# Tail of the two-layer recurrence: last-step residual add moved to the Vector engine, final output chunk stored one step at a time

A Trainium2 kernel in raw Bass, reviewed for correctness before it was run.

## The reference

~~~python
import numpy as np
import jax
import jax.numpy as jnp
def _softmax(x, axis=-1):
    return jax.nn.softmax(x, axis=axis)
def _gelu(x):
    return jax.nn.gelu(x, approximate=True)
def _silu(x):
    return jax.nn.silu(x)
def _sigmoid(x):
    return jax.nn.sigmoid(x)
def _layernorm(x, axis=-1, eps=1e-05):
    m = jnp.mean(x, axis=axis, keepdims=True)
    v = jnp.var(x, axis=axis, keepdims=True)
    return (x - m) / jnp.sqrt(v + eps)
def _scatter_add(tgt, idx, src, axis=0):
    return tgt.at[idx].add(src)
def _segment_sum(src, seg, n):
    return jax.ops.segment_sum(src, seg, n)
kernel_name = 'mk_cond_resid_d2_seqx_r2_6e4bb0'
def setup_inputs(seed: int=0):
    np.random.seed(seed)
    _w = jnp.asarray
    def _rec_inputs():
        import jax
        import jax.numpy as jnp
        _rk = jax.random.key(seed)
        x = -1.528e-05 + 0.9999 * jax.random.normal(jax.random.fold_in(_rk, 1), (128, 128, 512), jnp.float32)
        _lenS = 128 - jax.random.randint(jax.random.fold_in(_rk, 7), (128,), 0, max(1, 128 // 4) + 1, jnp.int32)
        _lenS2 = 128 - jax.random.randint(jax.random.fold_in(_rk, 8), (128,), 0, max(1, 128 // 4) + 1, jnp.int32)
        cond_1024 = -0.00608245 + 1.00131 * jax.random.normal(jax.random.fold_in(_rk, 11), (128, 512), jnp.float32)
        return (x, cond_1024)
    x, cond_1024 = _rec_inputs()
    def _L0_cond_setup():
        import jax, jax.numpy as jnp
        import numpy as np
        LATENT = 512
        key = jax.random.key(seed)
        k1, k2, k3, k4 = jax.random.split(key, 4)
        B, T, D = (64, 256, LATENT)
        h_t = jax.random.normal(k1, (B, D), dtype=jnp.float32)
        z = jax.random.normal(k2, (B, T, D), dtype=jnp.float32)
        bound = 1.0 / np.sqrt(2 * D)
        W = jax.random.uniform(k3, (D, 2 * D), minval=-bound, maxval=bound, dtype=jnp.float32)
        b = jax.random.uniform(k4, (D,), minval=-bound, maxval=bound, dtype=jnp.float32)
        alpha = jnp.full((D,), 0.1, dtype=jnp.float32)
        return {'h_t': h_t, 'z': z, 'W': W, 'b': b, 'alpha': alpha}
    _L0_cond_all = _L0_cond_setup()
    _L0_cond_in = {k: v for k, v in _L0_cond_all.items() if k in ('W', 'b', 'alpha')}
    del _L0_cond_all
    def _L1_cond_setup():
        import jax, jax.numpy as jnp
        import numpy as np
        N, T, D, H = (64, 256, 512, 512)
        key = jax.random.key(seed)
        k1, k2, k3, k4 = jax.random.split(key, 4)
        x = jax.random.normal(k1, (N, T, D), dtype=jnp.float32)
        h0 = jax.random.normal(k2, (N, H), dtype=jnp.float32)
        Wx = jax.random.normal(k3, (D, H), dtype=jnp.float32) / jnp.sqrt(jnp.float32(D))
        Wh = jax.random.normal(k4, (H, H), dtype=jnp.float32) / jnp.sqrt(jnp.float32(H))
        b = jnp.zeros((H,), dtype=jnp.float32)
        return {'x': x, 'h0': h0, 'Wx': Wx, 'Wh': Wh, 'b': b}
    _L1_cond_all = _L1_cond_setup()
    _L1_cond_in = {k: v for k, v in _L1_cond_all.items() if k in ('Wx', 'Wh', 'b')}
    del _L1_cond_all
    return {'x': x, 'cond_1024': cond_1024, 'L0_cond_W': _L0_cond_in['W'], 'L0_cond_b': _L0_cond_in['b'], 'L0_cond_alpha': _L0_cond_in['alpha'], 'L1_cond_Wx': _L1_cond_in['Wx'], 'L1_cond_Wh': _L1_cond_in['Wh'], 'L1_cond_b': _L1_cond_in['b']}
def reference(x, cond_1024, L0_cond_W, L0_cond_b, L0_cond_alpha, L1_cond_Wx, L1_cond_Wh, L1_cond_b):
    import jax
    import jax.numpy as jnp
    def _L0_cond_ref(h_t, z, W, b, alpha):
        import jax, jax.numpy as jnp
        import numpy as np
        LATENT = 512
        D = h_t.shape[-1]
        Wh = W[:, :D]
        Wz = W[:, D:]
        leak = 1.0 - alpha
        def step(h, z_t):
            gate = jax.nn.sigmoid(h @ Wh.T + z_t @ Wz.T + b)
            h_new = jnp.tanh(h * leak + gate * z_t)
            return (h_new, h_new)
        _, hs = jax.lax.scan(step, h_t, jnp.swapaxes(z, 0, 1))
        return jnp.swapaxes(hs, 0, 1)
    def _L1_cond_ref(x, h0, Wx, Wh, b):
        import jax, jax.numpy as jnp
        import numpy as np
        N, T, D, H = (64, 256, 512, 512)
        xw = jnp.einsum('ntd,dh->nth', x, Wx) + b
        def step(prev_h, xw_t):
            next_h = jnp.tanh(xw_t + prev_h @ Wh)
            return (next_h, next_h)
        _, hs = jax.lax.scan(step, h0, jnp.swapaxes(xw, 0, 1))
        return jnp.swapaxes(hs, 0, 1)
    x = x + _L0_cond_ref(cond_1024, x, L0_cond_W, L0_cond_b, L0_cond_alpha)
    x = x + _L1_cond_ref(x, cond_1024, L1_cond_Wx, L1_cond_Wh, L1_cond_b)
    return x
_drawn_inputs = setup_inputs
def setup_inputs(seed=0):
    import zlib
    import numpy as np
    out = dict(_drawn_inputs(seed))
    spreads = {'L0_cond_alpha': (0.10000000149011612, 0.6), 'L1_cond_b': (0.0, 0.1)}
    factors = {'L0_cond_b': 26.719}
    for name, (base, spread) in spreads.items():
        noise = np.random.default_rng([zlib.crc32(name.encode()), seed]).standard_normal(out[name].shape)
        drawn = base * np.exp(spread * noise) if base else spread * noise
        out[name] = jnp.asarray(drawn.astype(out[name].dtype))
    for name, factor in factors.items():
        out[name] = (out[name] * factor).astype(out[name].dtype)
    return out
~~~

## The kernel before

This version passed the check below.

~~~python
from contextlib import ExitStack
import concourse.bass as bass
from concourse import mybir
F32 = mybir.dt.float32
F32R = mybir.dt.float32r
ALU = mybir.AluOpType
ACT = mybir.ActivationFunctionType
P = 128
QUAD = 32
NQ = P // QUAD
CH = 2
RING = 2 * CH
DMA_INC = 16
def cond_recurrences(nc: bass.Bass, x, cond, W0, b0, alpha, Wx, Wh1, b1, out):
    B, T, D = x.shape
    K = D // P
    LOOPS = (T - 2) // RING
    CHUNKS = T // CH
    assert B == P and D == NQ * P and T % RING == 0
    with ExitStack() as ctx:
        def sb(name, shape, dt=F32):
            return ctx.enter_context(nc.sbuf_tensor(name, shape, dt))
        def bank(name):
            return ctx.enter_context(nc.psum_tensor(name, [P, D], F32))
        def sem(name):
            return ctx.enter_context(nc.semaphore(name))
        ident = sb("ident", [P, P])
        bias0 = sb("bias0", [P, D])
        bias1 = sb("bias1", [P, D])
        leak = sb("leak", [P, D])
        w0_rows = [sb(f"w0_rows_{n}", [P, K, D]) for n in ("wz", "wh0")]
        w1_raw = [sb(f"w1_raw_{n}", [P, K, D]) for n in ("wx", "wh1")]
        wz, wh0, wx, wh1 = [[sb(f"{n}_{part}", [P, K, D], F32R) for part in ("hi", "lo")]
                            for n in ("wz", "wh0", "wx", "wh1")]
        xs = sb("xs", [P, RING, D])
        xq = sb("xq", [P, 2, NQ, CH, P])
        h1q = sb("h1q", [P, D])
        outs = sb("outs", [P, RING, D])
        h_init = sb("h_init", [P, D])
        pre0 = sb("pre0", [P, D])
        gate = sb("gate", [P, D])
        gated = sb("gated", [P, D])
        leaked = sb("leaked", [P, D])
        arg0 = sb("arg0", [P, D])
        h0 = sb("h0", [P, 2, D])
        x1 = sb("x1", [P, 2, D])
        pre1 = sb("pre1", [P, D])
        h1 = sb("h1", [P, 2, D])
        xT = sb("xT", [P, 2, D])
        h1T = sb("h1T", [P, D])
        x1T = sb("x1T", [P, D])
        xT_hi, xT_lo = sb("xT_hi", [P, D], F32R), sb("xT_lo", [P, D], F32R)
        x1T_hi, x1T_lo = sb("x1T_hi", [P, D], F32R), sb("x1T_lo", [P, D], F32R)
        h0T_hi, h0T_lo = sb("h0T_hi", [P, D], F32R), sb("h0T_lo", [P, D], F32R)
        h1T_hi, h1T_lo = sb("h1T_hi", [P, D], F32R), sb("h1T_lo", [P, D], F32R)
        acc0 = [bank(f"acc0_{i}") for i in range(2)]
        acc1 = [bank(f"acc1_{i}") for i in range(2)]
        turn_h0 = bank("turn_h0")
        turn_w = [bank("turn_w"), *acc1]
        ident_zeroed, ident_ready = sem("ident_zeroed"), sem("ident_ready")
        vec_loaded = sem("vec_loaded")
        leak_ready = sem("leak_ready")
        cond_loaded = sem("cond_loaded")
        w_loaded = {n: sem(f"{n}_loaded") for n in ("wz", "wh0", "wx", "wh1")}
        w0_turned, w0_hi_made, w0_lo_made = sem("w0_turned"), sem("w0_hi_made"), sem("w0_lo_made")
        w1_hi_made, w1_lo_made = sem("w1_hi_made"), sem("w1_lo_made")
        x_loaded = [sem(f"x_loaded_{i}") for i in range(2)]
        xq_loaded = [sem(f"xq_loaded_{i}") for i in range(2)]
        stored = [sem(f"stored_{i}") for i in range(2)]
        x_turned = sem("x_turned")
        table_loaded = sem("table_loaded")
        first_input_done = sem("first_input_done")
        xT_hi_made, xT_lo_made = sem("xT_hi_made"), sem("xT_lo_made")
        acc0_done, pre0_made = sem("acc0_done"), sem("pre0_made")
        gate_made, gated_made, leaked_made = sem("gate_made"), sem("gated_made"), sem("leaked_made")
        arg0_made, h0_made = sem("arg0_made"), sem("h0_made")
        h0_turned = sem("h0_turned")
        h0T_hi_made, h0T_lo_made = sem("h0T_hi_made"), sem("h0T_lo_made")
        x1T_made, x1T_hi_made, x1T_lo_made = sem("x1T_made"), sem("x1T_hi_made"), sem("x1T_lo_made")
        x1_made = sem("x1_made")
        acc1_done, pre1_made, h1_made = sem("acc1_done"), sem("pre1_made"), sem("h1_made")
        h1_spread, h1_turned = sem("h1_spread"), sem("h1_turned")
        h1T_hi_made, h1T_lo_made = sem("h1T_hi_made"), sem("h1T_lo_made")
        out_made = sem("out_made")
        def slots(eng, slot, last):
            for s in range(RING + 1):
                slot(0, s)
            with eng.Fori(1, LOOPS) as q:
                for j in range(1, RING + 1):
                    slot(q, j)
            for s in range(LOOPS * RING + 1, last + 1):
                slot(0, s)
        def from_on(first, q, j):
            return not isinstance(q, int) or j >= first
        def before(end, q, j):
            return not isinstance(q, int) or j < end
        def in_quadrant(rows, q):
            return rows[..., q * P:(q + 1) * P]
        block = ctx.enter_context(nc.Block())
        @block.sync
        def _(sp):
            def load_w0(n, half):
                sp.dma_start(w0_rows[1 - half][:, :, :], W0[:, half * D:(half + 1) * D].rearrange(
                    "(j p) d -> p j d", p=P)).then_inc(w_loaded[n], DMA_INC)
            def load_x(first, parity):
                sp.dma_start(xs[:, parity * CH:(parity + 1) * CH, :],
                             x[:, bass.ds(first, CH), :]).then_inc(x_loaded[parity], DMA_INC)
            def load_xq(first, parity):
                for q in range(NQ):
                    sp.dma_start(xq[q * QUAD:(q + 1) * QUAD, parity].rearrange("b r t f -> b (r t) f"),
                                 in_quadrant(x[:, bass.ds(first, CH), :], q)).then_inc(xq_loaded[parity], DMA_INC)
            def store(first, parity):
                sp.dma_start(out[:, bass.ds(first, CH), :],
                             outs[:, parity * CH:(parity + 1) * CH, :]).then_inc(stored[parity], DMA_INC)
            def spread_h1(half):
                for q in range(NQ):
                    sp.dma_start(h1q[q * QUAD:(q + 1) * QUAD, :].rearrange("b (r f) -> b r f", r=NQ),
                                 in_quadrant(h1[:, half, :], q)).then_inc(h1_spread, DMA_INC)
            def held(step):
                return step if isinstance(step, int) else sp.snap(step)
            def slot(q, j):
                s = held(q * RING + j)
                after_s = held(q * RING + j + 1)
                load = j % CH == CH - 1 and before(T - 2 * CH, q, j)
                stores = from_on(1, q, j) and (j - 1) % CH == CH - 1
                if load:
                    load_from = held(q * RING + j + 1 + CH)
                if stores:
                    store_from = held(q * RING + j - CH)
                if load:
                    sp.wait_ge(x1_made, after_s)
                    load_x(load_from, j // CH % 2)
                    load_xq(load_from, j // CH % 2)
                if from_on(1, q, j) and before(T - 1, q, j):
                    sp.wait_ge(h1_made, s)
                    spread_h1((j - 1) % 2)
                if stores:
                    sp.wait_ge(out_made, s)
                    store(store_from, (j - 1) // CH % 2)
            load_w0("wz", 1)
            load_xq(0, 0)
            sp.dma_start(h_init[:, :], cond).then_inc(cond_loaded, DMA_INC)
            load_w0("wh0", 0)
            load_x(0, 0)
            for dst, src in ((leak, alpha), (bias0, b0), (bias1, b1)):
                sp.dma_start(dst[:, :], src.partition_broadcast(P)).then_inc(vec_loaded, DMA_INC)
            for n, dst, src in (("wx", w1_raw[0], Wx), ("wh1", w1_raw[1], Wh1)):
                sp.dma_start(dst[:, :, :], src.rearrange("(m c) n -> m c n", c=K)).then_inc(w_loaded[n], DMA_INC)
            load_xq(CH, 1)
            load_x(CH, 1)
            slots(sp, slot, T)
            for parity in range(2):
                sp.wait_ge(stored[parity], DMA_INC * (CHUNKS // 2))
        @block.tensor
        def _(pe):
            def turn(dst, src):
                for c in range(K):
                    mm = nc.tensor.transpose(dst[:, c * P:(c + 1) * P], src[:, c:D:K], ident[:, :])
                return mm
            def product(acc, left_hi, left_lo, w, opens, closes, lo_made, lo_count):
                for k in range(K):
                    for n, part in enumerate(w):
                        nc.tensor.matmul(acc[:, :], left_hi[:, k * P:(k + 1) * P], part[:, k, :],
                                         start=opens and k == 0 and n == 0, stop=False)
                pe.wait_ge(lo_made, lo_count)
                for k in range(K):
                    mm = nc.tensor.matmul(acc[:, :], left_lo[:, k * P:(k + 1) * P], w[0][:, k, :],
                                          start=False, stop=closes and k == K - 1)
                return mm
            def input0(q, j):
                pe.wait_ge(xT_hi_made, q * RING + j + 1)
                if from_on(2, q, j):
                    pe.wait_ge(pre0_made, q * RING + j - 1)
                return product(acc0[j % 2], xT_hi, xT_lo, wz, True, False, xT_lo_made, q * RING + j + 1)
            def slot(q, j):
                s = q * RING + j
                if before(T, q, j):
                    pe.wait_ge(h0T_hi_made, s + 1)
                    product(acc0[j % 2], h0T_hi, h0T_lo, wh0, False, True,
                            h0T_lo_made, s + 1).then_inc(acc0_done, 1)
                if from_on(1, q, j):
                    pe.wait_ge(x1T_hi_made, s)
                    if not from_on(2, q, j):
                        pe.wait_ge(w1_lo_made, K // 2)
                    if from_on(3, q, j):
                        pe.wait_ge(pre1_made, s - 2)
                    product(acc1[(j - 1) % 2], x1T_hi, x1T_lo, wx, True, False, x1T_lo_made, s)
                if before(T, q, j):
                    if before(T - 1, q, j):
                        input0(q, j + 1)
                    pe.wait_ge(h0_made, s + 1)
                    if from_on(1, q, j):
                        pe.wait_ge(x1T_made, s)
                    turn(turn_h0, h0[:, j % 2, :]).then_inc(h0_turned, 1)
                if not before(T, q, j):
                    pe.wait_ge(h1_made, s - 1)
                    pe.wait_ge(x1T_made, s)
                    turn(turn_h0, h1[:, j % 2, :]).then_inc(h1_turned, 1)
                if from_on(1, q, j):
                    if not from_on(2, q, j):
                        pe.wait_ge(w1_lo_made, K)
                    pe.wait_ge(h1T_hi_made, s)
                    product(acc1[(j - 1) % 2], h1T_hi, h1T_lo, wh1, False, True,
                            h1T_lo_made, s).then_inc(acc1_done, 1)
            pe.wait_ge(ident_ready, 1)
            for g in range(2 * K):
                if g == K:
                    pe.wait_ge(cond_loaded, DMA_INC)
                    turn(turn_h0, h_init).then_inc(h0_turned, 1)
                if g % K == 0:
                    pe.wait_ge(w_loaded["wh0" if g else "wz"], DMA_INC)
                if g == 2 * K - 1:
                    pe.wait_ge(w0_lo_made, K)
                    input0(0, 0).then_inc(first_input_done, 1)
                if g >= len(turn_w):
                    pe.wait_ge(w0_lo_made, g - len(turn_w) + 1)
                for jo in range(K):
                    mm = nc.tensor.transpose(turn_w[g % len(turn_w)][:, jo * P:(jo + 1) * P],
                                             w0_rows[g // K][:, jo, g % K:D:K], ident[:, :])
                mm.then_inc(w0_turned, 1)
            pe.wait_ge(w0_lo_made, 2 * K)
            slots(pe, slot, T)
        @block.scalar
        def _(act):
            def high_part(hi, whole, done):
                nc.scalar.activation(hi, whole, ACT.Copy).then_inc(done, 1)
            def high_x(q, j):
                act.wait_ge(x_turned, q * RING + j + 1)
                high_part(xT_hi[:, :], xT[:, j % 2, :], xT_hi_made)
            def high_w1(w, raw, n):
                act.wait_ge(w_loaded[n], DMA_INC)
                for k in range(0, K, 2):
                    high_part(w[0][:, k:k + 2, :], raw[:, k:k + 2, :], w1_hi_made)
            def slot(q, j):
                s = q * RING + j
                if before(T, q, j):
                    act.wait_ge(pre0_made, s + 1)
                    nc.scalar.activation(gate[:, :], pre0[:, :], ACT.Sigmoid).then_inc(gate_made, 1)
                    act.wait_ge(arg0_made, s + 1)
                    if from_on(2, q, j):
                        act.wait_ge(x1_made, s - 1)
                    nc.scalar.activation(h0[:, j % 2, :], arg0[:, :], ACT.Tanh).then_inc(h0_made, 1)
                if from_on(2, q, j):
                    act.wait_ge(h1_turned, s - 1)
                    high_part(h1T_hi[:, :], h1T[:, :] if before(T, q, j) else turn_h0[:, :], h1T_hi_made)
                if before(T, q, j):
                    act.wait_ge(h0_turned, s + 2)
                    high_part(h0T_hi[:, :], turn_h0[:, :], h0T_hi_made)
                    act.wait_ge(x1T_made, s + 1)
                    high_part(x1T_hi[:, :], x1T[:, :], x1T_hi_made)
                if not from_on(1, q, j):
                    high_w1(wh1, w1_raw[1], "wh1")
                if from_on(1, q, j):
                    act.wait_ge(pre1_made, s)
                    if from_on(3, q, j):
                        act.wait_ge(out_made, s - 2)
                        act.wait_ge(h1_spread, (s - 2) * NQ * DMA_INC)
                    nc.scalar.activation(h1[:, (j - 1) % 2, :], pre1[:, :], ACT.Tanh).then_inc(h1_made, 1)
                if before(T - 2, q, j):
                    high_x(q, j + 2)
            act.wait_ge(ident_ready, 1)
            nc.scalar.activation(gate[:, 0:1], ident[:, 0:1], ACT.Sigmoid).then_inc(table_loaded, 1)
            def high_w0(g):
                act.wait_ge(w0_turned, g + 1)
                high_part((wh0 if g // K else wz)[0][:, g % K, :], turn_w[g % len(turn_w)][:, :], w0_hi_made)
            for g in range(K):
                high_w0(g)
            high_x(0, 0)
            act.wait_ge(h0_turned, 1)
            high_part(h0T_hi[:, :], turn_h0[:, :], h0T_hi_made)
            high_part(h1T_hi[:, :], turn_h0[:, :], h1T_hi_made)
            for g in range(K, 2 * K):
                high_w0(g)
            act.wait_ge(first_input_done, 1)
            high_x(0, 1)
            high_w1(wx, w1_raw[0], "wx")
            slots(act, slot, T)
        @block.vector
        def _(dve):
            def low_part(lo, whole, hi, done):
                nc.vector.tensor_tensor(lo, whole, hi.bitcast(F32), ALU.subtract).then_inc(done, 1)
            def turn_quadrants(dst, src, done):
                nc.vector.transpose(dst.rearrange("p (c b r) -> p r c b", c=K, r=NQ),
                                    src.rearrange("p r (f c) -> p r c f", c=K)).then_inc(done, 1)
            def low_w1(w, raw, n, pairs):
                for i in pairs:
                    dve.wait_ge(w1_hi_made, n + i + 1)
                    low_part(w[1][:, 2 * i:2 * i + 2, :], raw[:, 2 * i:2 * i + 2, :], w[0][:, 2 * i:2 * i + 2, :],
                             w1_lo_made)
            def turn_x(q, j):
                if j % CH == 0:
                    dve.wait_ge(xq_loaded[j // CH % 2], (q + j // RING + 1) * NQ * DMA_INC)
                turn_quadrants(xT[:, j % 2, :], xq[:, j // CH % 2, :, j % CH, :], x_turned)
            def low_x(q, j):
                dve.wait_ge(xT_hi_made, q * RING + j + 1)
                low_part(xT_lo[:, :], xT[:, j % 2, :], xT_hi[:, :], xT_lo_made)
            def turn_h1(n):
                dve.wait_ge(h1_spread, n * NQ * DMA_INC)
                turn_quadrants(h1T[:, :], h1q[:, :].rearrange("p (r f) -> p r f", r=NQ), h1_turned)
            def low_h1(n, whole):
                dve.wait_ge(h1T_hi_made, n + 1)
                low_part(h1T_lo[:, :], whole, h1T_hi[:, :], h1T_lo_made)
            def slot(q, j):
                s = q * RING + j
                if before(T, q, j):
                    dve.wait_ge(acc0_done, s + 1)
                    nc.vector.tensor_tensor(pre0[:, :], acc0[j % 2][:, :], bias0[:, :],
                                            ALU.add).then_inc(pre0_made, 1)
                if from_on(1, q, j) and before(T - 1, q, j):
                    low_x(q, j + 1)
                if before(T, q, j):
                    dve.wait_ge(gate_made, s + 1)
                    if j % CH == 0:
                        dve.wait_ge(x_loaded[j // CH % 2], (q + j // RING + 1) * DMA_INC)
                    nc.vector.tensor_tensor(gated[:, :], gate[:, :], xs[:, j % RING, :],
                                            ALU.mult).then_inc(gated_made, 1)
                    dve.wait_ge(gated_made, s + 1)
                    dve.wait_ge(leaked_made, s + 1)
                    nc.vector.tensor_tensor(arg0[:, :], leaked[:, :], gated[:, :],
                                            ALU.add).then_inc(arg0_made, 1)
                if not from_on(1, q, j):
                    low_w1(wx, w1_raw[0], 0, range(1))
                if from_on(2, q, j):
                    if before(T, q, j):
                        turn_h1(s - 1)
                    low_h1(s - 1, h1T[:, :] if before(T, q, j) else turn_h0[:, :])
                if before(T, q, j):
                    dve.wait_ge(h0T_hi_made, s + 2)
                    low_part(h0T_lo[:, :], turn_h0[:, :], h0T_hi[:, :], h0T_lo_made)
                    nc.vector.tensor_tensor(x1T[:, :], turn_h0[:, :], xT[:, j % 2, :],
                                            ALU.add).then_inc(x1T_made, 1)
                if not from_on(1, q, j):
                    low_w1(wx, w1_raw[0], 0, range(1, K // 2))
                if from_on(1, q, j):
                    dve.wait_ge(acc1_done, s)
                    nc.vector.tensor_tensor(pre1[:, :], acc1[(j - 1) % 2][:, :], bias1[:, :],
                                            ALU.add).then_inc(pre1_made, 1)
                if before(T, q, j):
                    dve.wait_ge(x1T_hi_made, s + 1)
                    low_part(x1T_lo[:, :], x1T[:, :], x1T_hi[:, :], x1T_lo_made)
                if before(T - 2, q, j):
                    turn_x(q, j + 2)
                if not from_on(1, q, j):
                    low_w1(wh1, w1_raw[1], K // 2, range(K // 2))
            def low_w0(g):
                dve.wait_ge(w0_hi_made, g + 1)
                low_part((wh0 if g // K else wz)[1][:, g % K, :], turn_w[g % len(turn_w)][:, :],
                         (wh0 if g // K else wz)[0][:, g % K, :], w0_lo_made)
            for g in range(K):
                low_w0(g)
                if g == 1:
                    turn_x(0, 0)
            low_x(0, 0)
            turn_x(0, 1)
            dve.wait_ge(h1T_hi_made, 1)
            low_part(h0T_lo[:, :], turn_h0[:, :], h0T_hi[:, :], h0T_lo_made)
            low_part(h1T_lo[:, :], turn_h0[:, :], h1T_hi[:, :], h1T_lo_made)
            for g in range(K, 2 * K):
                low_w0(g)
            dve.wait_ge(vec_loaded, 3 * DMA_INC)
            nc.vector.tensor_scalar(leak[:, :], leak[:, :], -1.0, 1.0, ALU.mult, ALU.add).then_inc(leak_ready, 1)
            low_x(0, 1)
            slots(dve, slot, T)
        @block.gpsimd
        def _(pool):
            nc.gpsimd.memset(ident[:, :], 0.0).then_inc(ident_zeroed, 1)
            pool.wait_ge(ident_zeroed, 1)
            nc.gpsimd.affine_select(out=ident[:, :], in_=ident[:, :], compare_op=ALU.not_equal, fill=1.0,
                                    base=0, pattern=[[-1, P]], channel_multiplier=1).then_inc(ident_ready, 1)
            pool.wait_ge(cond_loaded, DMA_INC)
            pool.wait_ge(leak_ready, 1)
            nc.gpsimd.tensor_tensor(leaked[:, :], h_init[:, :], leak[:, :], ALU.mult).then_inc(leaked_made, 1)
            def slot(q, j):
                s = q * RING + j
                if before(T, q, j):
                    pool.wait_ge(h0_made, s + 1)
                    if j % CH == 0:
                        pool.wait_ge(x_loaded[j // CH % 2], (q + j // RING + 1) * DMA_INC)
                    if from_on(2, q, j):
                        pool.wait_ge(out_made, s - 1)
                    nc.gpsimd.tensor_tensor(x1[:, j % 2, :], xs[:, j % RING, :], h0[:, j % 2, :],
                                            ALU.add).then_inc(x1_made, 1)
                    if before(T - 1, q, j):
                        nc.gpsimd.tensor_tensor(leaked[:, :], h0[:, j % 2, :], leak[:, :],
                                                ALU.mult).then_inc(leaked_made, 1)
                if from_on(1, q, j):
                    m = j - 1
                    pool.wait_ge(h1_made, s)
                    pool.wait_ge(x1_made, s)
                    if m % CH == 0 and from_on(2 * CH, q, m):
                        pool.wait_ge(stored[m // CH % 2], (q + m // RING) * DMA_INC)
                    nc.gpsimd.tensor_tensor(outs[:, m % RING, :], x1[:, m % 2, :], h1[:, m % 2, :],
                                            ALU.add).then_inc(out_made, 1)
            slots(pool, slot, T)
_INS = ["x", "cond_1024", "L0_cond_W", "L0_cond_b", "L0_cond_alpha", "L1_cond_Wx", "L1_cond_Wh", "L1_cond_b"]
def kernel(**inputs):
    import numpy as _np
    import concourse.bacc as _bacc
    from concourse import mybir as _mybir
    from concourse.bass_utils import run_bass_kernel_spmd as _run
    nc = _bacc.Bacc("TRN2", target_bir_lowering=False, num_devices=1)
    arrays, args = {}, []
    for name in _INS:
        a = _np.ascontiguousarray(inputs[name])
        arrays[f"in_{name}_dram"] = a
        args.append(nc.dram_tensor(f"in_{name}_dram", a.shape, _mybir.dt.from_np(a.dtype),
                                   kind="ExternalInput").ap())
    args.append(nc.dram_tensor("out_dram", inputs["x"].shape, _mybir.dt.float32, kind="ExternalOutput").ap())
    cond_recurrences(nc, *args)
    r = _run(nc, [arrays], core_ids=[0])
    return r.results[0]["out_dram"]
~~~

## The change

The change shortens the serial tail after the last time step. The final chunk of two steps is stored as two single-step DMAs, so step 126 can leave while step 127 is still being computed. The last residual add moves from GpSimd to the Vector engine, which is idle by then and faster at a two-input add. GpSimd's slot sequence therefore ends one slot earlier, and the final waits count the extra store.

~~~diff
--- before.py
+++ after.py
@@ -111,8 +111,11 @@
                                  in_quadrant(x[:, bass.ds(first, CH), :], q)).then_inc(xq_loaded[parity], DMA_INC)
             def store(first, parity):
                 sp.dma_start(out[:, bass.ds(first, CH), :],
                              outs[:, parity * CH:(parity + 1) * CH, :]).then_inc(stored[parity], DMA_INC)
+            def store_step(step):
+                sp.dma_start(out[:, step:step + 1, :],
+                             outs[:, step % RING:step % RING + 1, :]).then_inc(stored[1], DMA_INC)
             def spread_h1(half):
                 for q in range(NQ):
                     sp.dma_start(h1q[q * QUAD:(q + 1) * QUAD, :].rearrange("b (r f) -> b r f", r=NQ),
                                  in_quadrant(h1[:, half, :], q)).then_inc(h1_spread, DMA_INC)
@@ -121,9 +124,9 @@
             def slot(q, j):
                 s = held(q * RING + j)
                 after_s = held(q * RING + j + 1)
                 load = j % CH == CH - 1 and before(T - 2 * CH, q, j)
-                stores = from_on(1, q, j) and (j - 1) % CH == CH - 1
+                stores = from_on(1, q, j) and before(T - CH + 1, q, j) and (j - 1) % CH == CH - 1
                 if load:
                     load_from = held(q * RING + j + 1 + CH)
                 if stores:
                     store_from = held(q * RING + j - CH)
@@ -136,8 +139,11 @@
                     spread_h1((j - 1) % 2)
                 if stores:
                     sp.wait_ge(out_made, s)
                     store(store_from, (j - 1) // CH % 2)
+                if not before(T - CH + 1, q, j):
+                    sp.wait_ge(out_made, s)
+                    store_step(s - 1)
             load_w0("wz", 1)
             load_xq(0, 0)
             sp.dma_start(h_init[:, :], cond).then_inc(cond_loaded, DMA_INC)
             load_w0("wh0", 0)
@@ -148,10 +154,10 @@
                 sp.dma_start(dst[:, :, :], src.rearrange("(m c) n -> m c n", c=K)).then_inc(w_loaded[n], DMA_INC)
             load_xq(CH, 1)
             load_x(CH, 1)
             slots(sp, slot, T)
-            for parity in range(2):
-                sp.wait_ge(stored[parity], DMA_INC * (CHUNKS // 2))
+            sp.wait_ge(stored[0], DMA_INC * (CHUNKS // 2))
+            sp.wait_ge(stored[1], DMA_INC * (CHUNKS // 2 - 1 + CH))
         @block.tensor
         def _(pe):
             def turn(dst, src):
                 for c in range(K):
@@ -341,8 +347,13 @@
                 if before(T - 2, q, j):
                     turn_x(q, j + 2)
                 if not from_on(1, q, j):
                     low_w1(wh1, w1_raw[1], K // 2, range(K // 2))
+                if not before(T, q, j):
+                    dve.wait_ge(x1_made, s)
+                    dve.wait_ge(h1_made, s)
+                    nc.vector.tensor_tensor(outs[:, (j - 1) % RING, :], x1[:, (j - 1) % 2, :],
+                                            h1[:, (j - 1) % 2, :], ALU.add).then_inc(out_made, 1)
             def low_w0(g):
                 dve.wait_ge(w0_hi_made, g + 1)
                 low_part((wh0 if g // K else wz)[1][:, g % K, :], turn_w[g % len(turn_w)][:, :],
                          (wh0 if g // K else wz)[0][:, g % K, :], w0_lo_made)
@@ -371,28 +382,27 @@
             pool.wait_ge(leak_ready, 1)
             nc.gpsimd.tensor_tensor(leaked[:, :], h_init[:, :], leak[:, :], ALU.mult).then_inc(leaked_made, 1)
             def slot(q, j):
                 s = q * RING + j
-                if before(T, q, j):
-                    pool.wait_ge(h0_made, s + 1)
-                    if j % CH == 0:
-                        pool.wait_ge(x_loaded[j // CH % 2], (q + j // RING + 1) * DMA_INC)
-                    if from_on(2, q, j):
-                        pool.wait_ge(out_made, s - 1)
-                    nc.gpsimd.tensor_tensor(x1[:, j % 2, :], xs[:, j % RING, :], h0[:, j % 2, :],
-                                            ALU.add).then_inc(x1_made, 1)
-                    if before(T - 1, q, j):
-                        nc.gpsimd.tensor_tensor(leaked[:, :], h0[:, j % 2, :], leak[:, :],
-                                                ALU.mult).then_inc(leaked_made, 1)
+                pool.wait_ge(h0_made, s + 1)
+                if j % CH == 0:
+                    pool.wait_ge(x_loaded[j // CH % 2], (q + j // RING + 1) * DMA_INC)
+                if from_on(2, q, j):
+                    pool.wait_ge(out_made, s - 1)
+                nc.gpsimd.tensor_tensor(x1[:, j % 2, :], xs[:, j % RING, :], h0[:, j % 2, :],
+                                        ALU.add).then_inc(x1_made, 1)
+                if before(T - 1, q, j):
+                    nc.gpsimd.tensor_tensor(leaked[:, :], h0[:, j % 2, :], leak[:, :],
+                                            ALU.mult).then_inc(leaked_made, 1)
                 if from_on(1, q, j):
                     m = j - 1
                     pool.wait_ge(h1_made, s)
                     pool.wait_ge(x1_made, s)
                     if m % CH == 0 and from_on(2 * CH, q, m):
                         pool.wait_ge(stored[m // CH % 2], (q + m // RING) * DMA_INC)
                     nc.gpsimd.tensor_tensor(outs[:, m % RING, :], x1[:, m % 2, :], h1[:, m % 2, :],
                                             ALU.add).then_inc(out_made, 1)
-            slots(pool, slot, T)
+            slots(pool, slot, T - 1)
 _INS = ["x", "cond_1024", "L0_cond_W", "L0_cond_b", "L0_cond_alpha", "L1_cond_Wx", "L1_cond_Wh", "L1_cond_b"]
 def kernel(**inputs):
     import numpy as _np
     import concourse.bacc as _bacc
~~~

## The check

The check is the build for the chip, then a run in the instruction-level simulator with its race detector on. The run must end, and the outputs must be finite and agree with the reference within bounds. The ways it can end:

A. it passes
B. a data race: two accesses to the same memory (SBUF, PSUM or DRAM) that nothing orders, a PSUM bank conflict among them
C. a semaphore race: a wait that different increments can meet, or an increment or clear that is not ordered with a wait and can change what the wait sees
D. deadlock or hang: instructions wait on each other for ever, whether the build finds the cycle, the simulator stops, or the run times out
E. NaN or inf turns up in an output or on the way
F. wrong values: finite, but they differ from the reference by more than the check allows
G. a read of memory that was never written or still holds another tile's data, or an access out of bounds
H. the build refuses the kernel: no space, an operand or instruction that the hardware rules do not allow, or a check of the builder such as low-precision accumulation
I. the chip stops the program with an error

## The review, before the run

With T=128, RING=4, CH=2 and LOOPS=31, the prologue runs slots 0–4, the loop runs 5–124, and the tail runs 125–128 with `q=0, j=s`. GpSimd now ends at slot 127.

**Checked and found safe**
- Store coverage: chunk stores run at j=2,4,…,126 (steps 0–125). `store_step` runs at 127 and 128 (steps 126 and 127, ring slots 2 and 3). Every step is stored once.
- Final waits: `stored[0]` gets 32 stores. `stored[1]` gets 31 chunks (1,3,…,61) plus 2 steps, which is 33 = `CHUNKS // 2 - 1 + CH`.
- GpSimd with `before(T, q, j)` removed: j never exceeds 127, so x1 is still made 128 times. `leaked` still stops through `before(T - 1, q, j)`.
- Operands of the new add: `x1_made >= 128` and `h1_made >= 128` cover x1 half 1 and h1 half 1. Nothing overwrites either half later.
- Deadlock: the Vector engine issues pre1 for slot 128 before it waits on h1, so there is no cycle. `out_made` totals 127+1, which meets SP's last wait.
- Shapes, dtypes and arithmetic: `[P,1,D]` DMAs on both sides, and the same fp32 add. PSUM use is unchanged.

**Doubtful: outs ring slot 3**
The new add writes `outs[:, (j - 1) % RING, :]`, which is slot 3. The last reader of slot 3 is the store of chunk 61 (steps 122 and 123, `outs[:, 2:4]`), issued by SP in slot 124.

Its completion is the 31st increment of `stored[1]`. The only wait for it before the kernel's end is GpSimd's, at m=126: `pool.wait_ge(stored[m // CH % 2], (q + m // RING) * DMA_INC)`, that is 31·16. In the old code the m=127 add followed on the same engine and inherited that wait.

The Vector engine has no such wait, so every path to it must be followed:
- `x1_made = 128` comes from GpSimd's x1 add in slot 127, which precedes the stored wait in program order.
- `h1_made = 128` comes from ScalarE after `out_made >= 126` and `h1_spread >= 126*64`. Neither waits on `stored`.
- GpSimd's only instruction after the stored wait is the step-126 add. Its `out_made` increment to 127 is needed only by SP.

So nothing the program waits on orders the DMA's read of slot 3 before the Vector write. Later spread DMAs from the same issuer are waited on, but the Trainium skill's "DMA: Bandwidth & Descriptors" page names the DMA's own completion semaphore as the ordering a kernel has. In practice the store ends several steps earlier, so the values would probably be right. A happens-before detector still sees an unordered read and write.

**Doubtful: out_made has two producers**
GpSimd supplies increments 1–127 and the Vector engine one more. The Vector increment needs `x1_made=128` and `h1_made=128`, and both can arrive while GpSimd has not finished the step-126 add. ScalarE's tanh asks only for `out_made >= 126`.

SP's slot-127 `sp.wait_ge(out_made, s)` with s=127 can therefore be met by 126 GpSimd increments plus the Vector one. It would then store step 126 before it is written. SP's wait for 128 is unambiguous, and so are ScalarE's and GpSimd's waits for 126, because the Vector increment cannot precede them.

**Least trust**
The Vector engine's new final add deserves least trust. It lacks a wait on `stored[1]` at 31·16, and it lacks an order after GpSimd's 127th `out_made` increment. Both faults sit on one instruction. Its memory write comes before its semaphore increment, so an online detector would meet the outs conflict first. A detector that checks semaphores first, or treats one issuer's DMAs as ordered, would report the `out_made` ambiguity instead.

Chances: A 10%, B 46%, C 38%, D 1%, E 1%, F 1%, G 1%, H 1%, I 1%.

Forecast: B

## The result

The version failed with a semaphore race.

~~~text
SemaphoreRace: DVE (I-1669) increments semaphore 146:out_made from 127 to 128 and is not ordered after SP (I-214)'s wait for it >= 127, which can be met by Pool (I-1796) (incremented it to 127) and also by this update: on hardware the wait may pass after either.
~~~

## The repair

A later version passed the same check. Against the failing version:

~~~diff
--- before.py
+++ after.py
@@ -81,7 +81,7 @@
         acc1_done, pre1_made, h1_made = sem("acc1_done"), sem("pre1_made"), sem("h1_made")
         h1_spread, h1_turned = sem("h1_spread"), sem("h1_turned")
         h1T_hi_made, h1T_lo_made = sem("h1T_hi_made"), sem("h1T_lo_made")
-        out_made = sem("out_made")
+        out_made, last_out_made = sem("out_made"), sem("last_out_made")
         def slots(eng, slot, last):
             for s in range(RING + 1):
                 slot(0, s)
@@ -141,7 +141,10 @@
                     sp.wait_ge(out_made, s)
                     store(store_from, (j - 1) // CH % 2)
                 if not before(T - CH + 1, q, j):
-                    sp.wait_ge(out_made, s)
+                    if before(T, q, j):
+                        sp.wait_ge(out_made, s)
+                    else:
+                        sp.wait_ge(last_out_made, 1)
                     store_step(s - 1)
             load_w0("wz", 1)
             load_xq(0, 0)
@@ -352,7 +355,7 @@
                     dve.wait_ge(x1_made, s)
                     dve.wait_ge(h1_made, s)
                     nc.vector.tensor_tensor(outs[:, (j - 1) % RING, :], x1[:, (j - 1) % 2, :],
-                                            h1[:, (j - 1) % 2, :], ALU.add).then_inc(out_made, 1)
+                                            h1[:, (j - 1) % 2, :], ALU.add).then_inc(last_out_made, 1)
             def low_w0(g):
                 dve.wait_ge(w0_hi_made, g + 1)
                 low_part((wh0 if g // K else wz)[1][:, g % K, :], turn_w[g % len(turn_w)][:, :],
~~~

## Which parts matter

Each of these was run through the same check:

- only the part of the repair at lines 84 to 84 (from `out_made = sem("out_made")`) of the failing version: failed with a semaphore race, as before
- the repair without its part at lines 144 to 144 (from `sp.wait_ge(out_made, s)`) of the failing version: deadlocked ("DeadlockException: Deadlock detected! / simulate(): machine quiescent with 5 timeline(s) still parked — deadlock: /   core 0 I-1803: parked on SemWait { wait: SyncWait { sync_type: semaphore, id: 97, ant_name: Some("barrier_Pool_Activation_PE_DVE_SP_release"), wait_mode: sem_ge_imm, wait_value: Some(1), wait_reg: None }, receive_overhead_ns: 4 }")
- the repair without its part at lines 355 to 355 (from `h1[:, (j - 1) % 2, :], ALU.add).then_inc(out_made, 1)`) of the failing version: failed with a semaphore race, as before

## Why

**The fault.** The change gave `out_made` a second producer. GpSimd still increments it after each `outs` add, now 127 times (steps 0–126). The Vector engine's new add for step 127 ends in `.then_inc(out_made, 1)`. SP's new tail block waits twice on that one count: `sp.wait_ge(out_made, s)` with s=127 in slot 127 and s=128 in slot 128. The first is the only wait for 127 in the program, so it is the wait the message names.

The wait for 127 is meant to say that step 126 is in `outs`. It holds only if the 127th increment is GpSimd's. The Vector add waits for two things:

- `x1_made >= 128`. GpSimd raises it in slot 127, before its step-126 add in program order.
- `h1_made >= 128`. ScalarE raises it in slot 128 after waiting for `pre1_made`, for `out_made >= s - 2` (126) and for `h1_spread`.

Neither path passes through GpSimd's 127th increment or SP's wait. After that wait SP issues the two single-step stores, and the Vector engine waits for neither. The Vector increment may therefore land on 126 and satisfy SP in GpSimd's place. In the simulated run GpSimd came first ("Pool (I-1796) (incremented it to 127)") and the Vector engine moved 127 to 128. The detector objects that nothing forces this order.

The waits for 126 are not exposed. The Vector increment cannot come before `out_made` is 126, since both its inputs follow waits for 126.

**The repair.** The Vector add increments a new semaphore, `last_out_made`, and SP's slot 128 waits for `last_out_made >= 1`. Now `out_made` has GpSimd as its only producer, so the wait for 127 has one meaning. This is a cure: step 126 cannot be stored on the strength of step 127's add.

The part runs agree:

- The declaration alone fails with the same kind of race; nothing uses the new semaphore.
- Without the change at line 355 the Vector engine still increments `out_made`, and the race remains.
- Without the change at line 144 the kernel deadlocks. In code order, SP's wait for `out_made >= 128` comes before `store_step(127)` and the final `stored` waits. GpSimd's last increment, earlier in that chain, brings `out_made` only to 127, so SP waits for a 128th that no engine gives. The printed part of the message shows one timeline, parked at a barrier release. That the others wait there for SP is inferred.

**Not the fault.** The split stores, the `stored[1]` total of 33 and GpSimd's shortened slots are untouched by the repair.

The write to `outs` slot 3 is untouched too, and the repaired version passes, so the detector accepts it. The code offers an order. In slot 127 `turn_h1(126)` makes the Vector engine wait for spread 126, which SP issued in slot 126 after the chunk-61 store of slot 124. The Trainium skill's "DMA: Bandwidth & Descriptors" page says that when a later descriptor of one queue on one engine completes, earlier ones have finished reading. By its rule for the engine count, both DMAs use all 16 engines. Whether the detector reasons this way is not shown.

## On a chip

By the code it could do harm: if the Vector increment landed before GpSimd's step-126 add, SP could store ring slot 2 while it still held step 122's output, giving finite wrong values at step 126. It looks unlikely in practice, because from `h1_made` 127 the Vector path needs a transpose, the hi/lo split, matmuls, an add and a tanh, while GpSimd, if its earlier adds are done, then needs one add and an old store's completion. No chip run is shown.

## The review in hindsight

The review named the cause exactly: `sp.wait_ge(out_made, s)` with s=127 "can therefore be met by 126 GpSimd increments plus the Vector one". It nevertheless forecast B, giving C 38%.

The step that went wrong was "So nothing the program waits on orders the DMA's read of slot 3 before the Vector write." It noticed the later spread DMAs and set them aside with a rule that the skill page gives for a DMA reading what an earlier DMA wrote. The hazard here is the reverse: an earlier DMA's read must be finished before an engine's write. For reads the page says that when a later descriptor on the same queue and engine completes, the earlier one has finished reading.

The Vector engine does wait for such a later DMA: `dve.wait_ge(h1_spread, n * NQ * DMA_INC)` with n=126, in slot 127, before the new add. Checking the engine counts (128 partitions, and 32 against 128, both giving 16) would have weakened the suspicion.

The tie-break, "an online detector would meet the outs conflict first", then rested on a conflict that the detector did not report in the repaired version, where the Vector write has the same waits.

## What to carry to other kernels

When work moves to another engine, check every semaphore the moved instruction increments: if the old engine still increments it too, a wait on that count can be met by the wrong producer unless other waits order the increments. Give the new producer its own semaphore, and move the matching wait with it; here moving only the increment deadlocked and moving only the wait left the race. For an engine write after a DMA's read, look also for waits on later DMAs of the same queue and engines before calling it unordered.
